# A change to a kernel

A Trainium2 kernel in raw Bass. Each change is traced through the code before it is run; then its result is given, and at the end why.

## The inputs

From the reference program:

~~~python
kernel_name = 'mk_perceiver_d1_seqx_r2_53ed5f'
~~~

The reference program's inputs, by name, type and shape:

~~~text
x: float32 [8, 64, 512]
ctx_1024: float32 [8, 1601, 512]
L0_xattn_Wq: float32 [512, 512]
L0_xattn_bq: float32 [512]
L0_xattn_Wk: float32 [512, 512]
L0_xattn_bk: float32 [512]
L0_xattn_Wv: float32 [512, 512]
L0_xattn_bv: float32 [512]
L0_xattn_Wo: float32 [512, 512]
L0_xattn_bo: float32 [512]
L0_attn_Wl: float32 [512, 512]
L0_attn_Wr: float32 [512, 512]
L0_attn_att_l: float32 [1, 64]
L0_attn_att_r: float32 [1, 64]
L0_attn_Wf: float32 [512, 512]
L0_attn_ln_gamma: float32 [512]
L0_attn_ln_beta: float32 [512]
L0_ffn_router_w: float32 [8, 512]
L0_ffn_router_b: float32 [8]
L0_ffn_w1: float32 [8, 4096, 512]
L0_ffn_b1: float32 [8, 4096]
L0_ffn_w2: float32 [8, 512, 2048]
L0_ffn_b2: float32 [8, 512]
~~~

## The kernel

This version passes the check below. Parts that the changes do not touch are left out, as marked.

~~~python
import concourse.bass as bass
from concourse import mybir
from contextlib import ExitStack
F32 = mybir.dt.float32
I32 = mybir.dt.int32
U32 = mybir.dt.uint32
ALU = mybir.AluOpType
ACT = mybir.ActivationFunctionType
AX = mybir.AxisListType
P = 128
B, S, D = 8, 64, 512
KEYS = 1601
TOK = B * S
T = TOK // P
KD = D // P
JF = KEYS // P
REST = KEYS - JF * P
J = JF + 1
H, HD = 8, 64
E, FF = 8, 2048
M2 = FF // P
W = 64
CH_MAX = 2 * TOK // W + E
PAIRS = B // 2
NC = (KEYS + 511) // 512
NCOLS = [min(512, KEYS - n * 512) for n in range(NC)]
PIECES = 4
SCALE = 1.0 / float(D / 16) ** 0.5
EPS = 1e-5
LOWEST = -3.0e38
class Order:
    def __init__(self, eng, sem, base=0):
        self.eng, self.sem, self.base, self.n = eng, sem, base, 0
    def step(self, ins):
        self.n += 1
        ins.then_inc(self.sem, 1)
        return self.n
    def settle(self, n=None):
        self.eng.wait_ge(self.sem, self.base + (self.n if n is None else n))
    def link(self, ins):
        self.step(ins)
        self.settle()
def perceiver_layer(nc, x, ctx_in, ctxT_in_, wq, bq, wk, bk, wv, bv, wo, bo, wl, wr, att_l, att_r, wf, gamma, beta,
                    rw, rb, w1, b1, w2, b2, out):
    es = ExitStack()
    def sem(name):
        return es.enter_context(nc.semaphore(name))
    with es:
        NW1 = M2 * 2 * KD * P
        NW2 = M2 * D
        NARENA = 53170
        arena = es.enter_context(nc.sbuf_tensor("arena", [P, NARENA], F32))
        psum = es.enter_context(nc.psum_tensor("psum", [P, 8 * 512], F32))
        bank = [psum[:, i * 512:(i + 1) * 512] for i in range(8)]
        base_i = es.enter_context(nc.sbuf_tensor("base_i", [P, 2, E + 1], I32))
        dest_i = es.enter_context(nc.sbuf_tensor("dest_i", [P, 2, T], I32))
        rows_in = nc.dram_tensor("rows_in", [(CH_MAX + 2) * W, D], F32, kind="Internal").ap()
        rows_out = nc.dram_tensor("rows_out", [(CH_MAX + 2) * W, D], F32, kind="Internal").ap()
        def area(start, *shape):
            n = 1
            for s in shape:
                n *= s
            assert start + n <= NARENA, start + n
            v = arena[:, start:start + n]
            if len(shape) == 1:
                return v
            names = "abcd"[:len(shape)]
            return v.rearrange(f"p ({' '.join(names)}) -> p {' '.join(names)}",
                               **dict(zip(names[1:], shape[1:])))
        W1A, W2A, W1B = 0, NW1, NW1 + NW2
        w1buf = [area(W1A, PIECES, 2, KD, 512), area(W1B, PIECES, 2, KD, 512)]
        w2buf = area(W2A, M2, D)
        NT = 2 * KD * KEYS
        NCTX = J * D
# ... lines 75 to 77 left out
        def take(*shape):
            nonlocal at
            n = 1
            for d_ in shape:
                n *= d_
            at += n
            return area(at - n, *shape)
        wv_s, wo_s, wl_s, wr_s, wf_s = (take(KD, D) for _ in range(5))
        wq_s, wk_s, xnT = wl_s, wr_s, wf_s
        wvo = wv_s
        pr = take(KEYS)
        ao = take(D)
        place = take(S)
        same = take(P)
        zeros = take(P)
        qkT = take(KD, TOK)
        x2T = qkT
        assert at <= W1B + NW1, at
        at = W1B + NW1
        xres = take(T, D)
        xn = take(T, D)
        ident = take(P)
        gate = take(2, T)
        shared = at
        gamma_s, beta_s = take(D), take(D)
        qp = take(KD, P)
        qT = area(at, KD, TOK)
        hsT, h_nat, hT, att_p = take(KD, P), take(D), take(KD, P), take(D)
        fr = take(H, HD + 1)
        wide = [take(D) for _ in range(2)]
        yn = att_p
        hs_nat = wide[0]
        bo_s = wide[0]
        bv_w = wide[1].rearrange("p (k c) -> p k c", k=KD)
        aT = hT
        ones = take(P)
        below = take(P)
        bq_s, bk_s, bv_s = take(KD), take(KD), take(KD)
        iota, iota2, over, tri = take(E), take(E), take(E), take(E + 1, E)
        rb_s, rw_s = take(E), take(KD, E)
        attl_s, attr_s = take(HD), take(HD)
        stats, mv, rstd, half = take(T, 6), take(T, 2), take(T), take(1)
        bkq = take(T)
        bkq1, mx, mxr, nb, den, rec = (take(1) for _ in range(6))
        hden = take(H)
        sl, sr, slm, srx = take(H), take(H), take(H), take(2)
        lg = take(T, E)
        over_prT = at
        prT = take(J, P)
        endB = at
        at = over_prT
        mxl = wide[0][:, 0:P]
        eq, cand, lg2, rank = (take(T, E) for _ in range(4))
        hot = take(2, T, E)
        cand2 = take(2, T, E)
        both = take(T + 1, E)
        top = take(2, T)
        idx, ew, wsum = take(T), take(T), take(T)
        dst_f = take(2, T)
        chs, basef = take(E), take(2, E + 1)
        cmp8, cmp9 = take(E, E), take(E + 1, E)
        endC = at
        at = shared
        b1_s = [take(PIECES, 512) for _ in range(2)]
        cols = take(D)
        b2_s = [cols[0:W, :], take(D)[0:W, :]]
        yrow = cols[W:P, :]
        xg, landed = take(D)[0:W, :], take(D)[0:W, :]
        xgT = take(KD, W)
        glu = [xn[:, 2, :], take(512)]
        hid = [xn[:, 3, :], take(512)]
        hidT = xn[:, 0:2, :].rearrange("p u (c n) -> p u c n", c=4)
        endD = at
        assert max(endB, endC, endD) <= NARENA, (endB, endC, endD)
        got = area(W1A, 2, T, D)
        x_in = [sem(f"x_in{t}") for t in range(T)]
        wq_in, wk_in = sem("wq_in"), sem("wk_in")
        small_in = sem("small_in")
        wide_in, gb_in = sem("bo_in"), sem("gamma_beta_in")
        ctxT_in = [sem(f"ctxT_in{n}") for n in range(NC)]
        ctx_in_s = sem("ctx_in")
        wc_in = sem("wc_in")
        ident_ok, const_ok = sem("ident_ok"), sem("const_ok")
        p_order, v_order, a_order = sem("p_order"), sem("v_order"), sem("a_order")
        var_ok = [sem(f"var{n}_ok") for n in range(4)]
        rstd_ok = [sem(f"rstd{n}_ok") for n in range(4)]
        xn_ok, xb_ok = sem("xn_ok"), sem("xb_ok")
        xt_done, xnT_ok = sem("xt_done"), sem("xnT_ok")
        q_done, qT_ok = sem("q_done"), sem("qT_ok")
        qk_done, qkT_ok = sem("qk_done"), sem("qkT_ok")
        bkq_done, bkq_ok = sem("bkq_done"), sem("bkq_ok")
        qp_ok, sc_done, row_order, nb_ok, exp_ok = sem("qp_ok"), sem("sc_done"), sem("row_order"), sem("nb_ok"), sem("exp_ok")
        prt_done, prT_ok = sem("prt_done"), sem("prT_ok")
        av_done, rec_ok, ao_ok, at_done, aT_ok = sem("av_done"), sem("rec_ok"), sem("ao_ok"), sem("at_done"), sem("aT_ok")
        wvo_in, bv_ok, bvo_done, bo_ok = sem("wvo_in"), sem("bv_ok"), sem("bvo_done"), sem("bo_ok")
        wvo_done, wvo_ok, x1b_ok = sem("wvo_done"), sem("wvo_ok"), sem("x1b_ok")
        o_done, x1_ok = sem("o_done"), sem("x1_ok")
        h_ok, ht_done, hT_ok = sem("h_ok"), sem("ht_done"), sem("hT_ok")
        fl_done, fr_done, fr_ok = sem("fl_done"), sem("fr_done"), sem("fr_ok")
        side_order, sr_ok, srT_done, mxl_ok, srm_done = sem("side_order"), sem("sr_ok"), sem("srT_done"), sem("mxl_ok"), sem("srm_done")
        spread_ok, st_done, arg_ok, pexp_ok = sem("spread_ok"), sem("st_done"), sem("arg_ok"), sem("pexp_ok")
        hs_done, hn_ok, hst_done, hsT_ok = sem("hs_done"), sem("hn_ok"), sem("hst_done"), sem("hsT_ok")
# ... lines 180 to 198 left out
        def hold(eng, sem_, value):
            eng.wait_ge(sem_, value)
            eng.sem_inc(passed[eng.engine], 1)
        def chunk_range(eng, e):
            lo = eng.value_load(base_i[0:1, 0, bass.ds(e, 1)], min_val=0, max_val=CH_MAX - 1)
            hi = eng.value_load(base_i[0:1, 0, bass.ds(e + 1, 1)], min_val=1, max_val=CH_MAX)
            return lo, hi
        def load_down(eng, e):
            for n in range(2):
                eng.dma_start(w2buf[:, n * (M2 // 2):(n + 1) * (M2 // 2), :].rearrange("p m d -> p (m d)"),
                             w2[bass.ds(e, 1), :, n * (NW2 // 2):(n + 1) * (NW2 // 2)].rearrange("o p c -> (o p) c"))\
                  .then_inc(w2_in[n], 16)
        def load_biases(eng, e, r):
            for a_ in range(2):
                eng.dma_start(b1_s[r][a_ * W:(a_ + 1) * W, :, :].rearrange("p q c -> p (q c)"),
                             b1[bass.ds(e, 1), a_, :].rearrange("o c -> (o c)").partition_broadcast(W)).then_inc(bias_in[r], 16)
            eng.dma_start(b2_s[r], b2[bass.ds(e, 1), :].rearrange("o c -> (o c)").partition_broadcast(W)).then_inc(bias_in[r], 16)
        @block.sync
        def _(sp):
            for t in range(T):
                sp.dma_start(xres[:, t, :], x[t * P:(t + 1) * P, :]).then_inc(x_in[t], 16)
            sp.dma_start(wq_s, wq).then_inc(wq_in, 16)
            sp.dma_start(wk_s, wk).then_inc(wk_in, 16)
            def load_turned(i, n):
                o_ = n * 2 * KD * 512
                w_ = 2 * KD * NCOLS[n]
                sp.dma_start(ctxT[n].rearrange("p a k c -> p (a k c)"),
                             ctxT_in_[bass.ds(i, 1), :, o_:o_ + w_].rearrange("o p c -> (o p) c")).then_inc(ctxT_in[n], 16)
            def load_rows(i):
                for a_ in range(2):
                    rows = ctx_in[bass.ds(i * 2 + a_, 1), :, :].rearrange("o k d -> (o k) d")
                    sp.dma_start(ctx[a_][:, 0:JF, :],
                                 rows[0:JF * P, :].rearrange("(p j) d -> p j d", j=JF)).then_inc(ctx_in_s, 16)
                    sp.dma_start(ctx[a_][0:REST, JF, :], rows[JF * P:KEYS, :]).then_inc(ctx_in_s, 16)
            for n in range(NC):
                load_turned(0, n)
            sp.dma_start(wv_s, wv).then_inc(wvo_in, 16)
            sp.dma_start(wo_s, wo).then_inc(wvo_in, 16)
            load_rows(0)
            sp.wait_ge(bkq_done, 1)
            for src, dst in ((wl, wl_s), (wr, wr_s), (wf, wf_s)):
                sp.dma_start(dst, src).then_inc(wc_in, 16)
            with sp.Fori(1, PAIRS) as i:
                for n in range(NC):
                    sp.wait_ge(sc_done, i * NC + (n + 1 - NC))
                    load_turned(i, n)
                sp.wait_ge(av_done, i)
                load_rows(i)
            def load_weights(e, r, pieces, last=None):
                for n in pieces:
                    if last is not None:
                        sp.wait_ge(up_done, last * PIECES + (n + 1))
                    sp.dma_start(w1buf[r][:, n, :, :, :].rearrange("p a k c -> p (a k c)"),
                                 w1[bass.ds(e, 1), :, n * (NW1 // PIECES):(n + 1) * (NW1 // PIECES)].rearrange("o p c -> (o p) c"))\
                      .then_inc(w1_in[r][n], 16)
            sp.wait_ge(const_ok, 1)
            wide_zeros = zeros.unsqueeze(1).to_broadcast([P, (CH_MAX + 2) * W * D // (P * P), P])
            for table in (rows_in, rows_out):
                sp.dma_start(table.rearrange("(p m) (k c) -> p (m k) c", p=P, c=P), wide_zeros).then_inc(filled, 16)
            sp.wait_ge(av_done, PAIRS)
            load_weights(0, 0, range(PIECES))
            load_down(sp, 0)
            sp.wait_ge(o_done, T)
            load_weights(1, 1, [0])
            sp.wait_ge(fr_done, T)
            load_weights(1, 1, [1])
            sp.wait_ge(wf_done, T)
            load_weights(1, 1, [2])
            sp.wait_ge(lg_done, T)
            sp.wait_ge(filled, 32)
            sp.wait_ge(xg_in, 16)
            load_weights(1, 1, [3])
            sp.wait_ge(base_ok, 1)
            with sp.Fori(0, E // 2 - 1) as ep:
                for r in range(2):
                    lo, _ = chunk_range(sp, ep * 2 + r)
                    last = sp.value_load(base_i[0:1, 1, bass.ds(ep * 2 + (r + 1), 1)], min_val=0, max_val=CH_MAX - 1)
                    sp.wait_ge(yrow_ok, lo + 1)
                    load_weights(ep * 2 + (r + 2), r, range(PIECES), last)
            for t in range(T):
                sp.wait_ge(res_ok, 2 * (t + 1))
                sp.dma_start(out[t * P:(t + 1) * P, :], xres[:, t, :]).then_inc(stored, 16)
            sp.wait_ge(stored, 16 * T)
        @block.gpsimd
        def _(pool):
            g = nc.gpsimd
            o = Order(pool, p_order)
            def layer_rstd(kind, n, col):
                pool.wait_ge(var_ok[kind], n + 1)
                g.tensor_tensor(rstd[:, col:col + 1], mv[:, col, 1:2], half, ALU.pow).then_inc(rstd_ok[kind], 1)
            o.link(g.memset(half, -0.5))
            o.link(g.memset(ident, 0.0))
            g.affine_select(out=ident, in_=ident, compare_op=ALU.not_equal, fill=1.0, base=0,
                            pattern=[[-1, P]], channel_multiplier=1).then_inc(ident_ok, 1)
            for n in range(T):
                layer_rstd(0, n, n)
            o.link(g.memset(ones, 1.0))
            o.link(g.memset(fr[:, :, HD:HD + 1], 1.0))
            o.link(g.memset(same, 0.0))
            o.link(g.memset(below, 1.0))
            o.link(g.memset(place, 0.0))
            o.link(g.memset(tri.rearrange("p a b -> p (a b)"), 0.0))
            for e in range(E):
                o.link(g.memset(iota[:, e:e + 1], float(e)))
                o.link(g.memset(iota2[:, e:e + 1], float(e + 2 * E)))
                o.link(g.memset(over[:, e:e + 1], float(W * e) if e else -1.0))
            o.settle()
            o.link(g.affine_select(out=below, in_=below, compare_op=ALU.is_ge, fill=0.0, base=-1,
                                   pattern=[[1, P]], channel_multiplier=-1))
            o.link(g.affine_select(out=place, in_=place, compare_op=ALU.not_equal, fill=1.0, base=0,
                                   pattern=[[-1, S]], channel_multiplier=1))
            o.link(g.affine_select(out=place, in_=place, compare_op=ALU.not_equal, fill=1.0, base=-S,
                                   pattern=[[-1, S]], channel_multiplier=1))
# ... lines 312 to 316 left out
            pool.wait_ge(small_in, 16 * 7)
            g.tensor_copy(bv_w, bv_s.unsqueeze(2).to_broadcast([P, KD, P])).then_inc(bv_ok, 1)
            def queries(i):
                g.tensor_copy(qp, qkT[:, :, bass.ds(i * P, P)]).then_inc(qp_ok, 1)
            def tile_rows(ap, t):
                return ap[:, bass.ds(t, 1), :].rearrange("p o d -> p (o d)")
            def tile_c(t, more):
                layer_rstd(1, t, 1)
                if more:
                    pool.wait_ge(sc_done, t * NC + 2 * NC)
                    queries(t + 2)
                pool.wait_ge(h_ok, t + 1)
                rows = tile_rows(xres, t)
                g.tensor_tensor(rows, rows, beta_s, ALU.add).then_inc(x1b_ok, 1)
                layer_rstd(2, t, 2)
                layer_rstd(3, t, 3)
# ... lines 333 to 338 left out
            for t in range(T):
                g.tensor_tensor(xres[:, t, :], xres[:, t, :], bo_s, ALU.add).then_inc(xb_ok, 1)
            pool.wait_ge(gb_in, 32)
            with pool.Fori(0, PAIRS - 2) as t:
# ... lines 343 to 348 left out
            for k in range(2):
                for t in range(T):
                    pool.indirect_dma_start(
                        out=rows_in, out_offset=bass.IndirectOffsetOnAxis(ap=dest_i[:, k, t:t + 1].bitcast(U32), axis=0),
                        in_=xn[:, t, :], in_offset=None).then_inc(scattered, 16)
            pool.wait_ge(gate_ok, 1)
            pool.wait_ge(scattered, 16 * 2 * T)
# ... lines 356 to 371 left out
            for t in range(T):
                for k in range(2):
                    pool.indirect_dma_start(
                        out=got[:, k, t, :], out_offset=None, in_=rows_out,
                        in_offset=bass.IndirectOffsetOnAxis(ap=dest_i[:, k, t:t + 1].bitcast(U32), axis=0)).then_inc(got_in[t], 16)
        @block.scalar
        def _(act):
# ... lines 379 to 383 left out
            act.dma_start(rb_s, rb.partition_broadcast(P)).then_inc(small_in, 16)
            act.dma_start(attl_s, att_l.partition_broadcast(P)).then_inc(small_in, 16)
            act.dma_start(attr_s, att_r.partition_broadcast(P)).then_inc(small_in, 16)
            act.dma_start(gamma_s, gamma.partition_broadcast(P)).then_inc(gb_in, 16)
            act.dma_start(beta_s, beta.partition_broadcast(P)).then_inc(gb_in, 16)
# ... lines 389 to 402 left out
            def wide_exp(i):
                act.wait_ge(nb_ok, i + 1)
                a.activation(pr, psum[:, 0:KEYS], ACT.Exp, bias=nb, scale=SCALE, accum_out=den).then_inc(exp_ok, 1)
            def turned_exps(i):
                for n in range(NC):
                    act.wait_ge(prt_done, i * NC + (n + 1))
                    if n < NC - 1:
                        ins = a.activation(prT[:, 4 * n:4 * n + 4, :], bank[n].rearrange("p (j c) -> p j c", j=4), ACT.Copy)
                    else:
                        ins = a.activation(prT[0:REST, JF, :], bank[n][0:REST, 0:P], ACT.Copy)
                    ins.then_inc(prT_ok, 1)
            def turned(dst, src, done, n, ok):
                act.wait_ge(done, n)
                a.activation(dst, src.rearrange("p (k c) -> p k c", k=KD), ACT.Copy).then_inc(ok, 1)
            def turned_x2(t):
                turned(x2T[:, :, t * P:(t + 1) * P], bank[t], x2t_done, t + 1, xT_ok)
            def right_side(t):
                act.wait_ge(fr_done, t + 1)
                a.activation(fr[:, :, 0:HD], bank[7].rearrange("p (h d) -> p h d", h=H), ACT.Copy).then_inc(fr_ok, 1)
            def heads(t):
                act.wait_ge(arg_ok, t + 1)
                a.activation(att_p, att_p, ACT.Exp).then_inc(pexp_ok, 1)
                turned(hsT, bank[5], hst_done, t + 1, hsT_ok)
# ... lines 426 to 431 left out
            with act.Fori(1, PAIRS) as i:
                turned(hT, bank[5], ht_done, i, hT_ok)
                wide_exp(i)
                right_side(i - 1)
# ... lines 436 to 438 left out
            for t in range(T - 1):
                turned_x2(t)
            turned(hT, bank[5], ht_done, T, hT_ok)
            right_side(PAIRS - 1)
            heads(PAIRS - 1)
# ... lines 444 to 454 left out
            def expert(e):
                lo, hi = chunk_range(act, e)
                with act.Fori(lo, hi) as c:
                    for u in range(2):
                        act.wait_ge(lin_ok, c * 2 + (u + 1))
                        a.activation(glu[u], glu[u], ACT.Silu).then_inc(silu_ok, 1)
                        act.wait_ge(hidt_done, c * 2 + (u + 1))
                        a.activation(hidT[:, u, :, :], bank[5 + u][:, :].rearrange("p (c n) -> p c n", c=4),
                                     ACT.Copy).then_inc(hidT_ok, 1)
                return hi
            def next_down(e, hi):
                act.wait_ge(down_done, hi)
                load_down(act, e + 1)
# ... lines 468 to 477 left out
        def _(pe):
            mm = nc.tensor.matmul
            def tr(dst, src, n=P):
                return nc.tensor.transpose(dst, src, ident[0:n, 0:n])
            def blocks(dst, lhs, rhs):
                for k in range(KD):
                    ins = mm(dst, lhs(k), rhs(k), start=(k == 0), stop=(k == KD - 1))
                return ins
            pe.wait_ge(ident_ok, 1)
            for t in range(T):
# ... lines 488 to 493 left out
            for m in range(KD):
                blocks(bank[(0, 1, 6, 7)[m]][:, :], lambda k: wq_s[:, k, m * P:(m + 1) * P], lambda k: xnT[:, k, :])\
                    .then_inc(q_done, 1)
            pe.wait_ge(qT_ok, KD)
            pe.wait_ge(wk_in, 16)
            for m in range(KD):
                blocks(bank[2 + m][:, :], lambda k: wk_s[:, k, m * P:(m + 1) * P], lambda k: qT[:, k, :])\
                    .then_inc(qk_done, 1)
            for t in range(T):
                ins = blocks(bank[0][:, t:t + 1], lambda k: qT[:, k, t * P:(t + 1) * P], lambda k: bk_s[:, k:k + 1])
            ins.then_inc(bkq_done, 1)
            pe.wait_ge(qkT_ok, KD)
            pe.wait_ge(bkq_ok, 1)
            def scores(i, n):
                hold(pe, ctxT_in[n], i * 16 + 16)
                for k in range(KD):
                    for a_ in range(2):
                        ins = mm(psum[a_ * S:(a_ + 1) * S, n * 512:n * 512 + NCOLS[n]], qp[:, k, a_ * S:(a_ + 1) * S],
                                 ctxT[n][:, a_, k, :], start=(k == 0), stop=(k == KD - 1))
                ins.then_inc(sc_done, 1)
            def turn_exps(i):
                hold(pe, exp_ok, i + 1)
                for n in range(NC):
                    for j in range(4 * n, min(4 * n + 4, J)):
                        w_ = REST if j == JF else P
                        ins = tr(bank[n][0:w_, (j % 4) * P:(j % 4 + 1) * P], pr[:, j * P:j * P + w_])
                    ins.then_inc(prt_done, 1)
            def weigh(i, js):
                for j in js:
                    if j == 0:
                        hold(pe, ctx_in_s, i * 64 + 64)
                    if j % 4 == 0:
                        hold(pe, prT_ok, i * NC + (j // 4 + 1))
                    w_ = REST if j == JF else P
                    for a_ in range(2):
                        ins = mm(bank[4][a_ * S:(a_ + 1) * S, :], prT[0:w_, j, a_ * S:(a_ + 1) * S], ctx[a_][0:w_, j, :],
                                 start=(j == 0), stop=(j == J - 1))
                    if j == J - 1:
                        ins.then_inc(av_done, 1)
            def turn(dst, src, ok, n, done):
                hold(pe, ok, n)
                for k in range(KD):
                    ins = tr(dst[:, k * P:(k + 1) * P], src[:, k * P:(k + 1) * P])
                ins.then_inc(done, 1)
            def project(dst, lhsT, w_, ok, n, done):
                hold(pe, ok, n)
                blocks(dst, lambda k: lhsT[:, k, :], lambda k: w_[:, k, :]).then_inc(done, 1)
            def fold_projections():
                pe.wait_ge(wvo_in, 32)
                pe.wait_ge(bv_ok, 1)
                blocks(bank[7], lambda k: bv_w[:, k, :], lambda k: wo_s[:, k, :]).then_inc(bvo_done, 1)
                for m in range(KD):
                    if m == KD - 1:
                        pe.wait_ge(bo_ok, 1)
                    blocks(bank[4 + m], lambda k: wv_s[:, k, m * P:(m + 1) * P], lambda k: wo_s[:, k, :]).then_inc(wvo_done, 1)
            def turn_x2(t):
                turn(bank[t], xn[:, t, :], xn2_ok, t + 1, x2t_done)
            def logits(t):
                pe.wait_ge(xT_ok, t + 1)
                blocks(bank[4][:, t * E:(t + 1) * E], lambda k: x2T[:, k, t * P:(t + 1) * P], lambda k: rw_s[:, k, :])\
                    .then_inc(lg_done, 1)
            def step_bc(i, b, c):
                t = i - 1
                if b:
                    hold(pe, qp_ok, i + 1)
                    scores(i, 0)
                else:
                    turn_x2(0)
                if c:
                    project(bank[7], aT, wvo, aT_ok, t + 1, o_done)
                if b:
                    scores(i, 1)
                    scores(i, 2)
                else:
                    turn_x2(1)
                    turn_x2(2)
                    logits(0)
                if c:
                    hold(pe, y_free, t + 1)
                    turn(bank[5], h_nat, h_ok, t + 1, ht_done)
                if b:
                    scores(i, 3)
                else:
                    logits(1)
                    logits(2)
                if c:
                    project(bank[6], hT, wl_s, hT_ok, t + 1, fl_done)
                    blocks(bank[7], lambda k: hT[:, k, :], lambda k: wr_s[:, k, :]).then_inc(fr_done, 1)
                else:
                    fold_projections()
                if b:
                    turn_exps(i)
                if not c:
                    pe.wait_ge(wvo_ok, KD)
                if c:
                    hold(pe, sr_ok, t + 1)
                    tr(bank[5][0:H, 0:P], sr).then_inc(srT_done, 1)
                if b:
                    weigh(i, range(0, 2))
                if c:
                    hold(pe, mxl_ok, t + 1)
                    mm(bank[5][:, 256:256 + H], mxl[0:H, :], ident[0:H, 0:H], start=True, stop=True).then_inc(srm_done, 1)
                if b:
                    weigh(i, range(2, 5))
                if c:
                    hold(pe, spread_ok, t + 1)
                    for n in range(2):
                        ins = mm(bank[6 + n], same, wide[n], start=True, stop=True)
                    ins.then_inc(st_done, 1)
                if b:
                    weigh(i, range(5, 8))
                if c:
                    hold(pe, pexp_ok, t + 1)
                    for h in range(H):
                        for b_ in range(2):
                            n = h % 4 * (HD + 1)
                            ins = mm(bank[6 + h // 4][b_ * S:(b_ + 1) * S, n:n + HD + 1], att_p[b_ * S:(b_ + 1) * S, h * S:(h + 1) * S],
                                     fr[b_ * S:(b_ + 1) * S, h, :], start=True, stop=True)
                    ins.then_inc(hs_done, 1)
                if b:
                    weigh(i, range(8, 10))
                if c:
                    turn(bank[5], hs_nat, hn_ok, t + 1, hst_done)
                if b:
                    weigh(i, range(10, J))
                if c:
                    project(bank[5], hsT, wf_s, hsT_ok, t + 1, wf_done)
                if b:
                    turn(bank[7], ao, ao_ok, i + 1, at_done)
            step_bc(0, True, False)
            pe.wait_ge(const_ok, 1)
            pe.wait_ge(wc_in, 16 * 3)
            with pe.Fori(1, PAIRS) as i:
                step_bc(i, True, True)
            step_bc(PAIRS, False, True)
            turn_x2(T - 1)
# ... lines 630 to 636 left out
            def turn_rows(arrived, n):
                hold(pe, arrived, n)
                for k in range(KD):
                    ins = tr(bank[7][:, k * W:(k + 1) * W], xg[:, k * P:(k + 1) * P], W)
                ins.then_inc(xgt_done, 1)
            def up(r, q):
                for k in range(KD):
                    for a_ in range(2):
                        ins = mm(bank[q][a_ * W:(a_ + 1) * W, :], xgT[:, k, :], w1buf[r][:, q, a_, k, :],
                                 start=(k == 0), stop=(k == KD - 1))
                ins.then_inc(up_done, 1)
            def turn_hidden(c, u):
                pe.wait_ge(hid_ok, c * 2 + (u + 1))
                for n in range(4):
                    ins = tr(bank[5 + u][:, n * P:(n + 1) * P], hid[u][:, n * P:(n + 1) * P])
                ins.then_inc(hidt_done, 1)
            def down(u, n):
                for a_ in range(2):
                    ins = mm(bank[4][a_ * W:(a_ + 1) * W, :], hidT[:, u, n, a_ * W:(a_ + 1) * W],
                             w2buf[:, (u * 4 + n) * 2 + a_, :], start=(u == 0 and n == 0), stop=(u == 1 and n == 3))
                if u == 1 and n == 3:
                    ins.then_inc(down_done, 1)
# ... lines 659 to 674 left out
                                turn_hidden(c, 1)
                        turn_rows(xg_ok, c + 1)
                        hold(pe, w2_in[1], ep * 32 + (16 * r + 16))
                        hold(pe, hidT_ok, c * 2 + 2)
                        for n in range(4):
                            down(1, n)
        @block.vector
        def _(dve):
            v = nc.vector
            o = Order(dve, v_order)
            def norm_stats(kind, col, src, oc):
                dve.sem_inc(passed[dve.engine], 1)
                oc.link(v.bn_stats(stats[:, col, :], src))
                dve.sem_inc(passed[dve.engine], 1)
                oc.link(v.bn_aggr(mv[:, col, :], stats[:, col, :]))
                v.tensor_scalar(mv[:, col, 1:2], mv[:, col, 1:2], EPS, None, ALU.add).then_inc(var_ok[kind], 1)
            def normalise(kind, n, col, dst, src):
                dve.wait_ge(rstd_ok[kind], n + 1)
                return v.tensor_scalar(dst, src, mv[:, col, 0:1], rstd[:, col:col + 1], ALU.subtract, ALU.mult)
            for t in range(T):
                dve.wait_ge(x_in[t], 16)
                norm_stats(0, t, xres[:, t, :], o)
                if t:
                    normalise(0, t - 1, t - 1, xn[:, t - 1, :], xres[:, t - 1, :]).then_inc(xn_ok, 1)
            normalise(0, T - 1, T - 1, xn[:, T - 1, :], xres[:, T - 1, :]).then_inc(xn_ok, 1)
            def tile_rows(ap, t):
                return ap[:, bass.ds(t, 1), :].rearrange("p o d -> p (o d)")
            def row_max(i):
                ob = Order(dve, row_order, i * 3)
                ob.link(v.tensor_copy(bkq1, bkq[:, bass.ds(i, 1)]))
                hold(dve, sc_done, i * NC + NC)
                ob.link(v.tensor_reduce(mx, psum[:, 0:KEYS], AX.X, ALU.max))
                ob.link(v.tensor_tensor(mxr, mx, bkq1, ALU.add))
                v.tensor_scalar(nb, bkq1, mxr, SCALE, ALU.subtract, ALU.mult).then_inc(nb_ok, 1)
            def row_recip(i):
                dve.wait_ge(exp_ok, i + 1)
                v.reciprocal(rec, den).then_inc(rec_ok, 1)
            def attended(i):
                hold(dve, av_done, i + 1)
                hold(dve, rec_ok, i + 1)
                v.tensor_scalar(ao, bank[4], rec, None, ALU.mult).then_inc(ao_ok, 1)
            def add_cross(t):
                on = Order(dve, n_order, t * 13)
                hold(dve, o_done, t + 1)
                rows = tile_rows(xres, t)
                on.link(v.tensor_tensor(rows, bank[7], rows, ALU.add))
                norm_stats(1, 1, rows, on)
                normalise(1, t, 1, h_nat, rows).then_inc(h_ok, 1)
            def side(t, n):
                os_ = Order(dve, side_order, t * 10 + 4 * n)
                tmp = wide[n]
                if n:
                    dve.wait_ge(fr_ok, t + 1)
                    os_.link(v.scalar_tensor_tensor(out=tmp.rearrange("p (h d) -> p h d", h=H), in0=fr[:, :, 0:HD], scalar=0.01,
                                                    in1=fr[:, :, 0:HD], op0=ALU.mult, op1=ALU.max))
                else:
                    dve.wait_ge(fl_done, t + 1)
                    os_.link(v.tensor_scalar(tmp, bank[6], 0.01, None, ALU.mult))
                    os_.link(v.tensor_tensor(tmp, bank[6], tmp, ALU.max))
                th = tmp.rearrange("p (h d) -> p h d", h=H)
                att = (attl_s, attr_s)[n]
                os_.link(v.tensor_tensor(th, th, att.unsqueeze(1).to_broadcast([P, H, HD]), ALU.mult))
                ins = v.tensor_reduce((sl, sr)[n], th, AX.X, ALU.add)
                if n:
                    ins.then_inc(sr_ok, 1)
                else:
                    os_.link(ins)
            def spread_left(t):
                os_ = Order(dve, side_order, t * 10 + 6)
                dve.wait_ge(srT_done, t + 1)
                os_.link(v.tensor_reduce(srx[0:H, :], bank[5][0:H, 0:P].rearrange("h (b m) -> h b m", b=2), AX.X, ALU.max))
                v.tensor_copy(mxl[0:H, :].rearrange("h (b m) -> h b m", b=2),
                              srx[0:H, :].unsqueeze(2).to_broadcast([H, 2, S])).then_inc(mxl_ok, 1)
                dve.wait_ge(srm_done, t + 1)
                os_.link(v.tensor_tensor(slm, sl, bank[5][:, 256:256 + H], ALU.add))
                mask = place.unsqueeze(1).to_broadcast([P, H, S])
                os_.link(v.tensor_tensor(wide[0].rearrange("p (h n) -> p h n", h=H), sl.unsqueeze(2).to_broadcast([P, H, S]), mask, ALU.mult))
                v.tensor_tensor(wide[1].rearrange("p (h n) -> p h n", h=H), slm.unsqueeze(2).to_broadcast([P, H, S]), mask, ALU.mult)\
                    .then_inc(spread_ok, 1)
            def exponents(t):
                os_ = Order(dve, side_order, t * 10 + 9)
                dve.wait_ge(st_done, t + 1)
                os_.link(v.tensor_tensor(att_p.rearrange("p (h n) -> p h n", h=H), bank[6].rearrange("p (h n) -> p h n", h=H),
                                         sr.unsqueeze(2).to_broadcast([P, H, S]), ALU.add))
                v.tensor_tensor(att_p, att_p, bank[7], ALU.subtract).then_inc(arg_ok, 1)
            def shares(t):
                on = Order(dve, n_order, t * 13 + 3)
                dve.wait_ge(hs_done, t + 1)
                sums = [bank[6 + n][:, 0:4 * (HD + 1)].rearrange("p (h d) -> p h d", h=4) for n in range(2)]
                for n in range(2):
                    on.link(v.reciprocal(hden[:, 4 * n:4 * n + 4].unsqueeze(2), sums[n][:, :, HD:HD + 1]))
                to = hs_nat.rearrange("p (h d) -> p h d", h=H)
                for n in range(2):
                    ins = v.tensor_tensor(to[:, 4 * n:4 * n + 4, :], sums[n][:, :, 0:HD],
                                          hden[:, 4 * n:4 * n + 4].unsqueeze(2).to_broadcast([P, 4, HD]), ALU.mult)
                    if n:
                        ins.then_inc(hn_ok, 1)
                    else:
                        on.link(ins)
            def add_self(t):
                on = Order(dve, n_order, t * 13 + 6)
                dve.wait_ge(wf_done, t + 1)
                on.link(v.tensor_tensor(yn, bank[5], h_nat, ALU.add))
                dve.sem_inc(y_free, 1)
                norm_stats(2, 2, yn, on)
                on.link(v.scalar_tensor_tensor(out=yn, in0=yn, scalar=mv[:, 2, 0:1], in1=gamma_s, op0=ALU.subtract, op1=ALU.mult))
                rows = tile_rows(xres, t)
                hold(dve, x1b_ok, t + 1)
                hold(dve, rstd_ok[2], t + 1)
                on.link(v.scalar_tensor_tensor(out=rows, in0=yn, scalar=rstd[:, 2:3], in1=rows, op0=ALU.mult, op1=ALU.add))
                norm_stats(3, 3, rows, on)
                normalise(3, t, 3, tile_rows(xn, t), rows).then_inc(xn2_ok, 1)
            dve.wait_ge(bkq_ok, 1)
            dve.wait_ge(small_in, 16 * 7)
            dve.sem_inc(y_free, 1)
            dve.wait_ge(wide_in, 16)
            dve.wait_ge(bvo_done, 1)
            v.tensor_tensor(bo_s, bank[7], bo_s, ALU.add).then_inc(bo_ok, 1)
            row_max(0)
            row_recip(0)
            attended(0)
            dve.wait_ge(xb_ok, T)
            dve.wait_ge(gb_in, 32)
            with dve.Fori(1, PAIRS) as i:
                t = i - 1
                add_cross(t)
                row_max(i)
                side(t, 0)
                row_recip(i)
                side(t, 1)
                spread_left(t)
                exponents(t)
                shares(t)
                attended(i)
                add_self(t)
            t = PAIRS - 1
            add_cross(t)
            side(t, 0)
            side(t, 1)
            spread_left(t)
            exponents(t)
            shares(t)
            add_self(t)
            v.memset(both[:, T, :], 0.0)
            dve.wait_ge(lg_done, T)
            wideE = lambda ap: ap.unsqueeze(2).to_broadcast([P, T, E])
            wideT = lambda ap: ap.unsqueeze(1).to_broadcast([P, T, E])
            o.link(v.tensor_tensor(lg, bank[4][:, 0:T * E].rearrange("p (t e) -> p t e", t=T), wideT(rb_s), ALU.add))
            def pick(src, best, hot_):
                o.link(v.tensor_reduce(best, src, AX.X, ALU.max))
                o.link(v.tensor_tensor(eq, src, wideE(best), ALU.is_equal))
                o.link(v.scalar_tensor_tensor(out=cand, in0=eq, scalar=-2.0 * E, in1=wideT(iota2), op0=ALU.mult, op1=ALU.add))
                o.link(v.tensor_reduce(idx, cand, AX.X, ALU.min))
                o.link(v.tensor_tensor(hot_, wideT(iota), wideE(idx), ALU.is_equal))
            pick(lg, top[:, 0, :], hot[:, 0, :, :])
            o.link(v.scalar_tensor_tensor(out=lg2, in0=hot[:, 0, :, :], scalar=LOWEST, in1=lg, op0=ALU.mult, op1=ALU.add))
            pick(lg2, top[:, 1, :], hot[:, 1, :, :])
            v.tensor_tensor(both[:, 0:T, :], hot[:, 0, :, :], hot[:, 1, :, :], ALU.add).then_inc(hot_ok, 1)
            v.tensor_tensor(ew, top[:, 1, :], top[:, 0, :], ALU.subtract).then_inc(top_ok, 1)
            dve.wait_ge(rank_done, 1)
            o.link(v.tensor_tensor(cmp8, bank[5][:, T * E:(T + 1) * E].unsqueeze(2).to_broadcast([P, E, E]),
                                   over.unsqueeze(1).to_broadcast([P, E, E]), ALU.is_gt))
            o.link(v.tensor_reduce(chs, cmp8, AX.X, ALU.add))
            o.link(v.tensor_tensor(cmp9, chs.unsqueeze(1).to_broadcast([P, E + 1, E]), tri, ALU.mult))
            o.link(v.tensor_reduce(basef[:, 0, :], cmp9, AX.X, ALU.add))
            o.link(v.scalar_tensor_tensor(out=rank, in0=wideT(basef[:, 0, 0:E]), scalar=float(W),
                                          in1=bank[5][:, 0:T * E].rearrange("p (t e) -> p t e", t=T), op0=ALU.mult, op1=ALU.add))
            o.link(v.tensor_tensor(cand2, hot, rank.unsqueeze(1).to_broadcast([P, 2, T, E]), ALU.mult))
            o.link(v.tensor_reduce(dst_f, cand2, AX.X, ALU.add))
            v.tensor_copy(dest_i[:, :, :], dst_f).then_inc(dest_ok, 1)
            o.link(v.tensor_scalar(basef[:, 1, :], basef[:, 0, :], -1.0, None, ALU.add))
            v.tensor_copy(base_i[:, :, :], basef).then_inc(base_ok, 1)
            dve.wait_ge(ew_ok, 1)
            o.link(v.tensor_scalar(wsum, ew, 1.0, None, ALU.add))
            o.link(v.reciprocal(gate[:, 0, :], wsum))
            v.tensor_tensor(gate[:, 1, :], gate[:, 0, :], ew, ALU.mult).then_inc(gate_ok, 1)
            dve.wait_ge(xgt_done, 1)
            dve.wait_ge(dest_ok, 1)
            dve.wait_ge(gate_ok, 1)
            turned_rows = bank[7][:, 0:KD * W].rearrange("p (k c) -> p k c", k=KD)
            v.tensor_copy(xgT, turned_rows).then_inc(xgT_ok, 1)
            with dve.Fori(0, E // 2) as ep:
                for r in range(2):
                    lo, hi = chunk_range(dve, ep * 2 + r)
                    hold(dve, bias_in[r], ep * 48 + 48)
                    with dve.Fori(lo, hi) as c:
                        oc = Order(dve, sum_order, c * 3)
                        for u in range(2):
                            hold(dve, up_done, c * PIECES + (2 * u + 1))
                            v.tensor_tensor(glu[u], bank[2 * u][:, :], b1_s[r][:, 2 * u, :], ALU.add).then_inc(lin_ok, 1)
                            hold(dve, up_done, c * PIECES + (2 * u + 2))
                            oc.link(v.tensor_tensor(hid[u], bank[2 * u + 1][:, :], b1_s[r][:, 2 * u + 1, :], ALU.add))
                            dve.wait_ge(silu_ok, c * 2 + (u + 1))
                            v.tensor_tensor(hid[u], hid[u], glu[u], ALU.mult).then_inc(hid_ok, 1)
                        dve.wait_ge(xgt_done, c + 2)
                        v.tensor_copy(xgT, turned_rows).then_inc(xgT_ok, 1)
                        dve.wait_ge(y_stored, c * 16 + 16)
                        hold(dve, down_done, c + 1)
                        oc.link(v.tensor_tensor(yrow, bank[4][0:W, :], b2_s[r], ALU.add))
                        v.tensor_tensor(yrow, bank[4][W:P, :], yrow, ALU.add).then_inc(yrow_ok, 1)
            for t in range(T):
                dve.wait_ge(got_in[t], 32)
                for k in range(2):
                    v.scalar_tensor_tensor(out=xres[:, t, :], in0=got[:, k, t, :], scalar=gate[:, k, t:t + 1],
                                           in1=xres[:, t, :], op0=ALU.mult, op1=ALU.add).then_inc(res_ok, 1)
                    if k == 0:
                        dve.wait_ge(res_ok, 2 * t + 1)
def kernel(**inputs):
# ... lines 883 to 886 left out
    def cols(vec):
        return vec.reshape(-1, P).T
    def rows_of(mat):
        return mat.reshape(-1, P, mat.shape[1]).transpose(1, 0, 2)
    w1 = a["L0_ffn_w1"].reshape(E, 2, 2, 2, 512, KD, P)
    b1 = a["L0_ffn_b1"].reshape(E, 2, 2, 2, 512)
# ... lines 893 to 898 left out
    arrays = {
# ... lines 900 to 906 left out
        "wl": rows_of(a["L0_attn_Wl"].T), "wr": rows_of(a["L0_attn_Wr"].T),
        "att_l": a["L0_attn_att_l"].reshape(HD), "att_r": a["L0_attn_att_r"].reshape(HD),
        "wf": rows_of(a["L0_attn_Wf"].T), "gamma": a["L0_attn_ln_gamma"], "beta": a["L0_attn_ln_beta"],
        "rw": rows_of(a["L0_ffn_router_w"].T), "rb": a["L0_ffn_router_b"],
# ... lines 911 to 916 left out
    ins, args = {}, []
    for name, arr in arrays.items():
        arr = np.ascontiguousarray(arr)
        ins[f"in_{name}"] = arr
        args.append(nc.dram_tensor(f"in_{name}", arr.shape, mybir.dt.from_np(arr.dtype), kind="ExternalInput").ap())
    args.append(nc.dram_tensor("out", (TOK, D), F32, kind="ExternalOutput").ap())
    perceiver_layer(nc, *args)
    r = run_bass_kernel_spmd(nc, [ins], core_ids=[0])
    return r.results[0]["out"].reshape(B, S, D)
~~~

## The check

Each version is built for the chip and then run in the instruction-level simulator with its race detector on. The run must end, and the outputs must be finite and agree with the reference within bounds. A version can fail by a data race, a semaphore race, a deadlock, NaN or inf, wrong values, a read of memory that it has not written, or a refusal by the build. The simulator fills memory that was never written with NaN and refuses most reads of bytes that still belong to an earlier tile.

## Change 1, to the kernel above

~~~diff
--- before.py
+++ after.py
@@ -126,7 +126,7 @@
         prT = take(J, P)
         endB = at
         at = over_prT
-        mxl = wide[0][:, 0:P]
+        mxl = wide[1][:, 0:P]
         eq, cand, lg2, rank = (take(T, E) for _ in range(4))
         hot = take(2, T, E)
         cand2 = take(2, T, E)
@@ -260,7 +260,7 @@
             load_down(sp, 0)
             sp.wait_ge(o_done, T)
             load_weights(1, 1, [0])
-            sp.wait_ge(fr_done, T)
+            sp.wait_ge(fl_done, T)
             load_weights(1, 1, [1])
             sp.wait_ge(wf_done, T)
             load_weights(1, 1, [2])
@@ -577,8 +577,8 @@
                     logits(1)
                     logits(2)
                 if c:
-                    project(bank[6], hT, wl_s, hT_ok, t + 1, fl_done)
-                    blocks(bank[7], lambda k: hT[:, k, :], lambda k: wr_s[:, k, :]).then_inc(fr_done, 1)
+                    project(bank[7], hT, wr_s, hT_ok, t + 1, fr_done)
+                    blocks(bank[6], lambda k: hT[:, k, :], lambda k: wl_s[:, k, :]).then_inc(fl_done, 1)
                 else:
                     fold_projections()
                 if b:
@@ -720,31 +720,29 @@
                 on.link(v.tensor_tensor(rows, bank[7], rows, ALU.add))
                 norm_stats(1, 1, rows, on)
                 normalise(1, t, 1, h_nat, rows).then_inc(h_ok, 1)
-            def side(t, n):
-                os_ = Order(dve, side_order, t * 10 + 4 * n)
-                tmp = wide[n]
-                if n:
-                    dve.wait_ge(fr_ok, t + 1)
-                    os_.link(v.scalar_tensor_tensor(out=tmp.rearrange("p (h d) -> p h d", h=H), in0=fr[:, :, 0:HD], scalar=0.01,
-                                                    in1=fr[:, :, 0:HD], op0=ALU.mult, op1=ALU.max))
-                else:
-                    dve.wait_ge(fl_done, t + 1)
-                    os_.link(v.tensor_scalar(tmp, bank[6], 0.01, None, ALU.mult))
-                    os_.link(v.tensor_tensor(tmp, bank[6], tmp, ALU.max))
-                th = tmp.rearrange("p (h d) -> p h d", h=H)
-                att = (attl_s, attr_s)[n]
-                os_.link(v.tensor_tensor(th, th, att.unsqueeze(1).to_broadcast([P, H, HD]), ALU.mult))
-                ins = v.tensor_reduce((sl, sr)[n], th, AX.X, ALU.add)
-                if n:
-                    ins.then_inc(sr_ok, 1)
-                else:
-                    os_.link(ins)
-            def spread_left(t):
-                os_ = Order(dve, side_order, t * 10 + 6)
+            def by_head(ap):
+                return ap.rearrange("p (h d) -> p h d", h=H)
+            def right(t):
+                os_ = Order(dve, side_order, t * 10)
+                th = by_head(wide[1])
+                dve.wait_ge(fr_ok, t + 1)
+                os_.link(v.scalar_tensor_tensor(out=th, in0=fr[:, :, 0:HD], scalar=0.01, in1=fr[:, :, 0:HD], op0=ALU.mult, op1=ALU.max))
+                os_.link(v.tensor_tensor(th, th, attr_s.unsqueeze(1).to_broadcast([P, H, HD]), ALU.mult))
+                v.tensor_reduce(sr, th, AX.X, ALU.add).then_inc(sr_ok, 1)
+            def left(t):
+                os_ = Order(dve, side_order, t * 10 + 2)
+                tmp, th = wide[0], by_head(wide[0])
+                dve.wait_ge(fl_done, t + 1)
+                os_.link(v.tensor_scalar(tmp, bank[6], 0.01, None, ALU.mult))
+                os_.link(v.tensor_tensor(tmp, bank[6], tmp, ALU.max))
                 dve.wait_ge(srT_done, t + 1)
                 os_.link(v.tensor_reduce(srx[0:H, :], bank[5][0:H, 0:P].rearrange("h (b m) -> h b m", b=2), AX.X, ALU.max))
                 v.tensor_copy(mxl[0:H, :].rearrange("h (b m) -> h b m", b=2),
                               srx[0:H, :].unsqueeze(2).to_broadcast([H, 2, S])).then_inc(mxl_ok, 1)
+                os_.link(v.tensor_tensor(th, th, attl_s.unsqueeze(1).to_broadcast([P, H, HD]), ALU.mult))
+                os_.link(v.tensor_reduce(sl, th, AX.X, ALU.add))
+            def spread_left(t):
+                os_ = Order(dve, side_order, t * 10 + 7)
                 dve.wait_ge(srm_done, t + 1)
                 os_.link(v.tensor_tensor(slm, sl, bank[5][:, 256:256 + H], ALU.add))
                 mask = place.unsqueeze(1).to_broadcast([P, H, S])
@@ -799,9 +797,9 @@
                 t = i - 1
                 add_cross(t)
                 row_max(i)
-                side(t, 0)
                 row_recip(i)
-                side(t, 1)
+                right(t)
+                left(t)
                 spread_left(t)
                 exponents(t)
                 shares(t)
@@ -809,8 +807,8 @@
                 add_self(t)
             t = PAIRS - 1
             add_cross(t)
-            side(t, 0)
-            side(t, 1)
+            right(t)
+            left(t)
             spread_left(t)
             exponents(t)
             shares(t)
~~~

### Trace

**Step 1. The hunks.**
- `mxl` moves from `wide[0][:, 0:P]` to `wide[1][:, 0:P]`: same size, no new space.
- On SP, the wait before `load_weights(1, 1, [1])` changes from `fr_done` to `fl_done`, count T = 4.
- On PE, the projection by `wr_s` into bank 7 now comes first and signals `fr_done`. The one by `wl_s` into bank 6 follows and signals `fl_done`.
- On DVE, `side` becomes `right` (`wide[1]`, `sr`, `side_order` base 10t) and `left` (`wide[0]`, banks 6 and 5, `srx`, `mxl`, `sl`, base 10t+2). `spread_left` starts at 10t+7.
- The call order in the loop and in the tail becomes `row_recip` (loop only), `right`, `left`, `spread_left`.

**Step 2. Does `side_order` still add up?**
`right` links two instructions, giving 10t+1 and 10t+2. Its reduce increments `sr_ok` instead. `left` links the `tensor_scalar` (3), the max (4), the `srx` reduce (5), the attention multiply (6) and the `sl` reduce (7). `mxl`'s copy increments only `mxl_ok`. `spread_left` starts at 7 and links `slm` (8) and `wide[0]` (9). `exponents` starts at 9 and links one, reaching 10.
At t=0 the settle values are 1..10, at t=1 11..20, and at t=3 (tail) 31..40. Each base equals the number already counted, so no wait passes early and none asks for too much.

**Step 3. PE order, banks 7 and 6.**
Can the `wr_s` product overwrite bank 7 while `add_cross` still reads it? `add_cross` links its read of `bank[7]`, then `normalise` increments `h_ok`. PE's `turn` holds on `h_ok`, ACT turns bank 5 into `hT` and raises `hT_ok`, and `project(bank[7], hT, wr_s, hT_ok, ...)` holds on that. The read is over.
Bank 6 was last read by `shares` of the previous trip. Those reads precede `hn_ok` (the first multiply is linked; the second, on bank 7, carries `hn_ok`), and PE held on `hn_ok` in that trip. For the first trip, `fold_projections` wrote banks 4 to 7, and `pe.wait_ge(wvo_ok, KD)` follows it. The lines raising `wvo_ok` are left out, but the change does not alter that wait.
The second product needs `hT` as well and has no hold of its own. It follows the first one's hold on the same engine, so its operand is ready.
While ACT reads bank 7 in `right_side`, PE writes bank 6. The Trainium skill's PSUM page puts collisions per bank and quadrant, so these two do not meet. Bank 7 is next written by the `same` matmul after `spread_ok`, which DVE raises only after waiting for `fr_ok`.

**Step 4. Who used `fr_done` to mean that both products were done?**
SP did: piece 1 of `w1buf[1]` may cover `wl_s` or `wr_s`; the `at` lines are left out. With `fl_done` ≥ 4, the later product of the last trip is complete. The TensorE page states that matmuls start and complete in program order, so the `wr_s` product is complete too. The old guarantee is kept under the other name.
ACT's `right_side` waits for `fr_done` and reads only bank 7, which is correct.
`hT` is also `aT`. Its next rewrite by ACT follows `at_done`, at the end of the PE step and after both products. In the tail the step ends without it, and no later printed line writes `hT` by that name; its bytes are reused by `b1_s[1]`.

**Step 5. `wide[1]` on the first trip.**
It was `bv_w`, written by Pool and read by PE for `bvo_done`. DVE waits for `bvo_done` before the loop, so `right(0)` writes a free buffer. `wide[0]` was `bo_s`, read by Pool's four adds; `dve.wait_ge(xb_ok, T)` precedes the loop.
In later trips PE reads `wide[1]` in the `same` matmul, closed by `st_done` in `exponents`. PE reads `hs_nat`, which is `wide[0]`, in `turn`. The later `wf_done` wait in `add_self` covers that before the next `left`.

**Step 6. Does the `mxl` copy overwrite `wide[1]` while the `sr` reduce still reads it?**
The reduce has no `side_order` link, and the Vector page warns that a DRAIN does not make a same-engine read-after-write safe; it does not say that a write after a read is safe either. The chain must therefore be found: the reduce raises `sr_ok`, PE holds on it and transposes `sr`, `srT_done` rises, and `dve.wait_ge(srT_done, t + 1)` stands before the `srx` reduce and the copy. The reduce is complete by then.
The copy fills `mxl[0:H, :]` as 2×64 = 128 columns from `srx`, whose reduce was linked. PE reads exactly `mxl[0:H, :]` after `mxl_ok`. The first new write to `wide[1]` is in `spread_left`, after `srm_done`, which PE attaches to that matmul. Both hazards around the move are covered.

**Step 7. Does the live left data survive the copy?**
Between the max and the attention multiply, `wide[0]` holds the left activation. With `mxl` at its old address the copy would have destroyed columns 0..127 on eight partitions. At the new address it touches only `wide[1]`, whose right data has already been reduced to `sr`. The multiply starts after the linked max, and the `sl` reduce follows a linked multiply. `spread_left` reads `sl` after settle 10t+7.
`sr` is rewritten next trip after `exponents` read it under a link; PE's transpose finished before `srT_done`.
`srx` is next written in a later trip, after the copy was confirmed through `mxl_ok` and `srm_done`.

**Step 8. Bank 5 and bank 6 reads.**
`left` reads bank 6 after `fl_done`; PE next writes bank 6 after `spread_ok`. PE may transpose `sr` into bank 5 at the same time, which is another bank. DVE reads bank 5 after `srT_done`, and PE's next write to it needs `mxl_ok`, raised after the linked `srx` reduce. The `slm` read follows `srm_done`; the next write to bank 5 is the `hs_nat` turn after `hn_ok`.

**Step 9. Can the new order form a wait cycle?**
Trip i=1: PE issues all scores, then `fr_done` and `fl_done`, then holds on `exp_ok` 2. DVE runs `row_max(1)` after `sc_done` 8 and raises `nb_ok` 2. ACT runs `wide_exp(1)`, then `right_side(0)`. DVE passes `row_recip`, gets `fr_ok` and raises `sr_ok` 1. PE turns the exponentials without waiting on DVE's left work and transposes `sr`. DVE already has `fl_done` 1, then receives `srT_done` 1 and raises `mxl_ok` 1. Before its matmul PE needs `weigh(1, range(0, 2))`, hence `prT_ok` from ACT. ACT's lines 436 to 438 are left out, but neither side of that exchange moved.
Trip i=3 is the same with counts 3 and 4. In the tail, PE runs `fr`, `fl` and the transpose with no weigh; DVE runs `right(3)`, `left(3)`. No circle forms.

**Step 10. Waits standing next to each other on DVE.**
The max's settle is now followed by the `srT_done` wait, and the `sl` settle by the `srm_done` wait, without `hold`. These are plain monotonic thresholds on semaphores that no printed line clears, so two in a row simply both have to pass. Operands: `scalar_tensor_tensor` reads `fr` twice at partition 0; bank 6 is the only PSUM input of the max. Both are legal.

**Step 11. Weighing.**
No count, bank or buffer is left open in the printed lines. The riskiest new access is the `mxl` copy into `wide[1]` behind an unlinked reduce, closed by `dve.wait_ge(srT_done, t + 1)` through `sr_ok`. The remaining doubt lies in the left-out lines. The forecast is a pass.

Verdict before the run: it passes the check (chance of passing: 92 in 100).

### Result

The version passed the check.

## Why change 1 passed

A near version failed with a data race:

~~~text
RaceCondition: Single-core race (core 0)
WRITE(arena) without proper synchronization with prior op READ(arena) which is PE instruction #553, but this WRITE is only synchronized with PE instructions through #552. The current op is SDMA packets on HWDGE queue of SP (qSPDynamicHW) engines 0,1,2,3,4,5,6,7,8,9,10,11,12,13,14,15 (#52 on engine 0).
Prior Instruction I-1426 :  PE Matmult out=[dt.float32@psum_set+3072:[[4096, 128], [1, 512]]] in=[dt.float32@arena_set+30216:[[53170, 128], [1, 512]], dt.float32@arena_set+47752:[[53170, 128], [1, 128]]] start_tensor_calc=True stop_tensor_calc=False tile_size=(128, 128) tile_position=(0, 0) 
[cut]
~~~

From that version to this one:

~~~diff
--- before.py
+++ after.py
@@ -261,5 +261,5 @@
             sp.wait_ge(o_done, T)
             load_weights(1, 1, [0])
-            sp.wait_ge(fr_done, T)
+            sp.wait_ge(fl_done, T)
             load_weights(1, 1, [1])
             sp.wait_ge(wf_done, T)
~~~

The easiest place to break was the reuse of `wl_s` by the expert weights. The change makes PE issue the `wr_s` product first with `fr_done`, and the `wl_s` product second with `fl_done`. SP overwrites that area in `load_weights(1, 1, [1])`.

From the code, W1B is 16384 + 8192 = 24576 and a piece is 4096 words, so piece 1 of `w1buf[1]` covers 28672 to 32767. The near version kept `sp.wait_ge(fr_done, T)`. Its message names PE #553, writing at psum 3072 (bank 6, the `wl_s` product) and reading arena 30216, inside piece 1. The SP write was ordered only through PE #552, likely the last `wr_s` matmul. `fr_done` then left the four `wl_s` matmuls uncovered.

`sp.wait_ge(fl_done, T)` waits for the last of them. It covers the `wr_s` product as well, because the TensorE page says matmuls complete in program order. The deciding rule, from code and message, is that a DMA write over bytes that another engine's instructions read, here PE's `wl_s` matmuls, needs a wait reaching the last of those readers.

The move of `mxl` holds by another chain: `sr_ok`, PE's transpose and `dve.wait_ge(srT_done, t + 1)` stand between the unlinked `sr` reduce and the copy into `wide[1]`.

On a chip. No chip run of this version is shown, and a pass in the simulator leaves that open.

The trace in hindsight. The forecast was right. Step 4 decided it: it asked who used `fr_done` to mean both products, found SP, and closed the question with `fl_done` and in-order matmul completion. Step 4 left open whether piece 1 "may cover `wl_s` or `wr_s`", since the `at` lines are left out; the near version's message settles the `wl_s` part with address 30216. Step 11 ranked the `mxl` copy as riskiest; its chain is sound, but the demonstrated fault lay at step 4's wait. Steps 3, 4 and 9 rested partly on left-out lines (`wvo_ok`, the `hT` rewrite, ACT's lines), and the pass shows no fault there in the simulator.

To carry over. When two products that each signal their own semaphore are swapped on PE, find every wait outside the consumer that used the later signal to mean both were done, such as a DMA reusing the weights' memory, and move it to the new later signal.
